# A change to a kernel

A Trainium2 kernel in raw Bass. Each change is traced through the code before it is run; then its result is given, and at the end why.

## The inputs

The reference program's inputs, by name, type and shape:

~~~text
L0_attn_x: float32 [2, 2048, 512]
L0_attn_norm_w: float32 [512]
L0_attn_norm_b: float32 [512]
L0_attn_x_proj_w: float32 [256, 512]
L0_attn_dt_proj_w: float32 [512, 128]
L0_attn_dt_proj_b: float32 [512]
L0_attn_A_log: float32 [512, 64]
L0_attn_D_param: float32 [512]
L0_attn_out_proj_w: float32 [512, 512]
L0_ffn_wa: float32 [512, 16]
L0_ffn_rg: float32 [16, 512, 256]
L0_ffn_rgb: float32 [16, 256]
L0_ffn_rw1: float32 [16, 512, 256]
L0_ffn_rb1: float32 [16, 256]
L0_ffn_rw2: float32 [16, 256, 512]
L0_ffn_rb2: float32 [16, 512]
L0_ffn_sg: float32 [2, 512, 256]
L0_ffn_sgb: float32 [2, 256]
L0_ffn_sw1: float32 [2, 512, 256]
L0_ffn_sb1: float32 [2, 256]
L0_ffn_sw2: float32 [2, 256, 512]
L0_ffn_sb2: float32 [2, 512]
~~~

## The kernel

This version passes the check below. Parts that the changes do not touch are left out, as marked.

~~~python
import itertools
from contextlib import ExitStack
import concourse.bass as bass
from concourse import mybir
F32 = mybir.dt.float32
U32 = mybir.dt.uint32
ALU = mybir.AluOpType
ACT = mybir.ActivationFunctionType
AX = mybir.AxisListType.X
P = 128
DIM = 512
G = DIM // P
T = 512
TS = T // P
BATCH, SEQ = 2, 2048
CPB = SEQ // T
CHUNKS = BATCH * CPB
TILES = CHUNKS * TS
NS = 64
RANK = 128
E, SH, F, TOPK = 16, 2, 256, 2
ITEMS = E + SH
FT = F // P
NPI = 4
ITERS = NS // NPI
BPC = 10
BLOCKS = BPC * CHUNKS
assert RANK == 2 * NS == P
assert BLOCKS >= TOPK * TILES + E - 1 and BPC + SH <= ITERS
NB = BPC // 2
EPS = 1e-5
UNITS = NS * G
HEAD = 4
AS = (3, 1, 2)
NA = len(AS)
# ... lines 36 to 90 stand in the diff
            self.order.append(turn)
            if kind == "gelu":
                q, place = divmod(latest[0] * 4 + latest[1] - 1 + gap, 4)
                assert q < NS
                self.act.setdefault((q, place + 1), []).append(turn)
                product = max(product, (q + 1, 0))
                continue
            at = free + gap
            for k in range(SIZE[kind]):
                self.pe.setdefault(at + k // dense, []).append((turn, k))
            last = self.end[turn] = at + (SIZE[kind] - 1) // dense
            free = last + 1
            q, j = divmod(last, 3)
            place = ((q, 2), (q, 3), (q + 1, 1))[j]
            if kind in BY_DVE:
                self.dve.setdefault((q, j + 2), []).append(turn)
# ... lines 107 to 115 stand in the diff
                self.sp.setdefault(q + 1, []).append(("wd", *turn))
                self.sp.setdefault(q + 2, []).append(("yo", *turn))
            if kind == "rgate" or kind in ("gate", "up") and turn[2] == FT - 1:
                self.sp.setdefault(q + 1, []).append(turn)
# ... lines 120 to 125 left out
            later = (2, "f"), (q + 1, "xT"), (9, "xn"), (self.end["s", TS - 1] // 3 + 2, "s")
        for at, what in later:
            self.sp.setdefault(at, []).append((what,))
# ... lines 129 to 149 stand in the diff
        if turn[0] == "gelu":
            begin, size = gated % RING, top - gated
            PIECES[c, turn] = [(a, b) for a, b in ((begin, min(begin + size, RING)), (0, begin + size - RING)) if a < b]
            count += len(PIECES[c, turn])
            for v in range(gated, top):
                GELUS[v] = count
# ... lines 156 to 162 stand in the diff
    def dram(name, shape, dt=F32):
        return nc.dram_tensor(name, shape, dt, kind="Internal").ap()
    xn_dram = dram("xn_scratch", [BATCH * SEQ, DIM])
    s_dram = dram("s_scratch", [BATCH * SEQ + T, DIM])
# ... lines 167 to 174 left out
    with ExitStack() as ctx:
        def sb(name, shape, dt=F32):
            return ctx.enter_context(nc.sbuf_tensor(name, shape, dt))
        def sem(name):
            return ctx.enter_context(nc.semaphore(name))
        xpw_sb = sb("xpw_sb", [P, G, RANK + 2 * NS])
        dtw_sb = sb("dtw_sb", [P, DIM])
# ... lines 182 to 189 left out
        eye_sb = sb("eye_sb", [P, P])
        tri_sb = sb("tri_sb", [P, P])
        ones_sb = sb("ones_sb", [P, P])
        iota_sb = sb("iota_sb", [P, P])
        gu = sb("gu", [P, RING, 2 * F])
# ... lines 195 to 197 left out
        swd = [sb(f"swd{e}", [P, FT, DIM]) for e in range(SH)]
        consts = (xpw_sb, xpw), (dtw_sb, dtw), (wa_sb, wa), (cols_sb, cols), (A, a_log), (eye_sb, eye), (iota_sb, iota)
        later_consts = ((ow_sb, ow), (eb_sb, eb), (eb2_sb, eb2), (tri_sb, tri), (mask_sb, mask), (tokid_sb, tokid),
# ... lines 201 to 209 stand in the diff
        zT = sb("zT", [P, G, T])
        stats = sb("stats", [P, TS, 6])
# ... lines 212 to 219 stand in the diff
        yacc = sb("yacc", [P, 2, DIM])
        ch = sb("ch", [P, NA, DIM])
        yT = gu_flat[:, G * T:2 * G * T].rearrange("p (g t) -> p g t", g=G)
# ... lines 223 to 226 left out
        hid = sb("hid", [P, SH, FT, T])
        aff = sb("aff", [P, TILES, E])
        top = sb("top", [P, TOPK, TILES])
# ... lines 230 to 239 left out
        part_f = sb("part_f", [P, 2, TOPK, TILES])
        be = sb("be", [P, 1])
        be_u = sb("be_u", [P, 1], U32)
# ... lines 243 to 250 stand in the diff
        h_b = (s_sb, wgu[:].rearrange("p a b c -> p (a b c)").rearrange("p (s d) -> p s d", s=TS))
        t_b = (zT, yT)
        x0_b = (x0T, hid[:].rearrange("p a b c -> p (a b) c"))
# ... lines 254 to 270 left out
        HT, COLS = TILES // 2, BLOCKS + 1
# ... lines 272 to 276 left out
        hT = [ctx.enter_context(nc.psum_tensor(f"hT{i}", [P, 512], F32)) for i in range(TS)]
        dA = [ctx.enter_context(nc.psum_tensor(f"dA{i}", [P, 512], F32)) for i in range(2)]
        FP = [ctx.enter_context(nc.psum_tensor(f"FP{i}", [P, 512], F32)) for i in range(2)]
        acc = {1: hT[2], 2: hT[3], 3: FP[1]}
        ffn = FP[0]
        s_bank = (hT[0], hT[1], dA[0], dA[1])
        pre_bank = [dA[0], dA[1], FP[0], FP[1]]
# ... lines 284 to 302 left out
        p1_act = sem("p1_act")
# ... lines 304 to 330 left out
        y_done = sem("y_done")
        state_done = sem("state_done")
        ycopy_done = sem("ycopy_done")
        dmat_done = sem("dmat_done")
# ... lines 335 to 340 stand in the diff
        bank_freed = sem("bank_freed")
        gelu_done = sem("gelu_done")
        shared_gelu = sem("shared_gelu")
        product_done = sem("product_done")
# ... lines 345 to 361 left out
        def _(sp):
# ... lines 363 to 368 left out
            for done in (*p1_out, *du_out, *xt_out, bt_out):
                sp.sem_inc(done, HEAD)
# ... lines 371 to 378 left out
            def store_b(c):
                sp.wait_ge(p1_act, c * 3 + 6)
                sp.dma_start(bt_dram[bass.ds(c * NS, NS), :], bcT[0:NS, :]).then_inc(bt_out, 16)
# ... lines 382 to 400 left out
            sp.dma_start(bt_dram[CHUNKS * NS:, :], bcT[0:NPI, :]).then_inc(bt_out, 16)
            store_du(CHUNKS - 1, 1)
            def expert(v):
                return sp.value_load(be_u[v:v + 1, 0:1], min_val=0, max_val=E - 1)
            def load_gate_up(v):
                i = expert(v)
# ... lines 407 to 418 stand in the diff
            def load_u(c, g):
                sp.dma_start(spl[:, g, :], u_dram[c, :, g, :]).then_inc(u_in[g], 16)
            def load_d(c, g):
                sp.dma_start(sp_b[0][:, g, :], d_dram[c, :, g, :]).then_inc(d_in[g], 16)
# ... lines 423 to 426 left out
            sp.wait_ge(bt_out, CHUNKS * 16 + 16 + HEAD)
            sp.wait_ge(du_out[1], CHUNKS * 16 + HEAD)
            for j in range(NPI):
# ... lines 430 to 437 stand in the diff
                    v = block_of(what, c) + 1
                    if v < BLOCKS:
                        sp.wait_ge(bank_filled, ORD[c, what] + 1)
# ... lines 441 to 449 stand in the diff
                        v = block_of(turn, c)
                        sp.wait_ge(bank_freed, ORD[c, turn] + 1)
# ... lines 452 to 460 stand in the diff
                elif kind == "xT":
                    sp.wait_ge(bank_filled, ORD[c, ("y",) if c else ("list",)] + 1)
                    sp.dma_start(x0T[:], xt_dram[c]).then_inc(xT_in, 16)
                elif kind == "xn":
                    if c:
                        sp.wait_ge(f_out, c * 16)
                    else:
                        sp.wait_ge(bank_filled, ORD[c, ("list",)] + 1)
                    sp.dma_start(xn0[:], xn_v[c]).then_inc(n_in, 16)
                elif kind == "s" and c:
                    sp.wait_ge(bank_freed, ORD[c, ("s", TS - 1)] + 1)
                    sp.dma_start(s_v[c], s_sb[:]).then_inc(s_out, 16)
# ... lines 473 to 496 left out
            def load_s(c):
                sp.dma_start(s4[c % 3], s_v[c + 1]).then_inc(s4_in[c % 3], 16)
            sp.wait_ge(bank_filled, ORD[LAST, ("rgate", BPC - 1)] + 1)
            load_x(0)
            sp.wait_ge(f_out, LAST * 16)
            sp.wait_ge(s_out, LAST * 16)
# ... lines 503 to 505 left out
            for q in range(4):
                for what in final.sp.get(NS + q, ()):
                    task(LAST, what)
            sp.wait_ge(scan_done, CHUNKS * UNITS + HEAD)
            load_s(0)
# ... lines 511 to 520 stand in the diff
                    load_x(c + 1)
                sp.wait_ge(o4_done, c + 1)
                sp.dma_start(out_v[c], x4[c % 2]).then_inc(out_dma[c % 2], 16)
                if c + 3 < LAST:
                    load_f(c + 3)
                    load_s(c + 3)
            for s in range(TS):
                sp.wait_ge(o4_done, LAST + s + 1)
                sp.dma_start(out_v[LAST, :, s, :], x4[LAST % 2][:, s, :]).then_inc(out_dma[LAST % 2], 16)
            sp.wait_ge(out_dma[0], CHUNKS // 2 * 16)
            sp.wait_ge(out_dma[1], (CHUNKS // 2 - 1 + TS) * 16)
            sp.wait_ge(yo_out, BLOCKS * 16 + HEAD)
            for g in range(G):
                sp.wait_ge(u_in[g], CHUNKS * 16)
                sp.wait_ge(d_in[g], CHUNKS * 16)
            for j in range(NPI):
# ... lines 537 to 543 stand in the diff
        def _(pool):
            pool.wait_ge(dve_const, 1)
            with pool.Fori(0, CHUNKS * 2) as r:
                wait_alone(pool, p1_stats, r + 1)
# ... lines 548 to 553 left out
            for i in range(2, 4):
                pool.wait_ge(later_in, 16 * len(later_consts))
                pool.wait_ge(col_done, i + 1)
                at = slice((i - 2) * HT, (i - 1) * HT)
                pool.tensor_tensor(cols_at[i], cols_at[i], tokid_sb[:, at].unsqueeze(2).to_broadcast([P, HT, COLS]),
                                   ALU.mult).then_inc(col_tok_pool, 1)
# ... lines 560 to 562 left out
            def expand(k, half):
                at = slice(half * 2, half * 2 + 2)
                pool.tensor_tensor(dbx[:, k % 2, at, :], spl[:, at, :],
                                   bbc[:, k, :].unsqueeze(1).to_broadcast([P, 2, T]), ALU.mult).then_inc(dbx_done, 1)
            for k in range(2):
                pool.wait_ge(b_in[k], 16)
                for half in range(2):
                    for g in range(half * 2, half * 2 + 2):
                        pool.wait_ge(u_in[g], 16)
# ... lines 572 to 581 stand in the diff
                    ahead = n + 2
                    if ahead < CHUNKS * NS:
                        pool.wait_ge(b_in[ahead % NPI], (ahead // NPI + 1) * 16)
                    for half in range(2):
                        if ahead < CHUNKS * NS:
# ... lines 587 to 589 left out
                            pool.wait_ge(scan_done, n * G + half * 2 + 2 + HEAD)
                            expand(ahead % NPI, half)
                        for turn in plans[c].pool.get((q, half), ()):
                            if turn[0] == "list":
                                pool.wait_ge(bank_freed, ORD[c, turn] + 1)
                                gather(0)
# ... lines 596 to 602 stand in the diff
                    pool.wait_ge(f4_done, (c - 2) * TOPK)
                for s in range(TS):
                    for j in range(TOPK):
                        tile = c * TS + s
# ... lines 607 to 612 stand in the diff
            pool.wait_ge(scan_done, CHUNKS * UNITS + HEAD)
            pool.wait_ge(state_done, CHUNKS * NS + HEAD)
# ... lines 615 to 622 left out
        def _(act):
            act.wait_ge(const_in, 16 * len(consts))
            act.activation(A[:], A[:], ACT.Exp).then_inc(a_exp, 1)
            for g in range(G):
                act.activation(dmat[:, g, :], eye_sb[:], ACT.Copy, scale=dpar[:, g:g + 1]).then_inc(dmat_done, 1)
            for done, n in ((p1_act, 3), (yo_out, HEAD), (relu_done, G),
                            (state_done, HEAD), (ch_done, NA)):
                act.sem_inc(done, n)
            def transposed(c, p, used=None):
                act.wait_ge(xt_out[p], (c - p) * 8 + HEAD)
                for g in range(G):
                    act.wait_ge(p1_tr, c * (2 * G) + (g + 1 + 2 * G))
                    act.activation(x0_b[p][:, g, :], x_bank[g][:], ACT.Copy).then_inc(p1_cp, 1)
                if used is not None:
                    act.wait_ge(u_done, used)
                for g in range(G):
                    act.wait_ge(p1_tr, c * (2 * G) + (G + g + 1 + 2 * G))
                    act.activation(t_b[p][:, g, :], pre_bank[g][:], ACT.Identity, scale=nw[:, g:g + 1],
                                   bias=nb[:, g:g + 1]).then_inc(p1_cp, 1)
            def projected(c, p):
                act.wait_ge(p1_pe, c * 4 + 1)
# ... lines 644 to 653 stand in the diff
                    act.activation(spl_b[p][:, g, :], pre_bank[g][:], ACT.Abs, bias=dtb[:, g:g + 1])\
                        .then_inc(abs_done, 1)
                    act.activation(sp_b[p][:, g, :], pre_bank[g][:], ACT.Relu, bias=dtb[:, g:g + 1])\
                        .then_inc(relu_done, 1)
            def softplus(c, p):
# ... lines 659 to 661 left out
                act.activation(spl_b[p][:], spl_b[p][:], ACT.Ln, bias=1.0).then_inc(ln_done, 1)
# ... lines 663 to 683 left out
            def keep(c, turn):
                kind, at = turn[0], turn[1:]
                act.wait_ge(bank_filled, ORD[c, turn] + 1)
                if kind == "y":
                    act.activation(zT[:, :, 0:P], ffn[:].rearrange("p (g t) -> p g t", g=G), ACT.Copy)\
                        .then_inc(bank_freed, 1)
                elif kind == "w":
                    act.activation(WT[:], ffn[0:ITEMS, :], ACT.Copy).then_inc(bank_freed, 1)
# ... lines 692 to 704 stand in the diff
                    act.activation(s_sb[:, at[0], :], ffn[:], ACT.Copy).then_inc(bank_freed, 1)
                elif kind == "gate":
                    e, f = at
# ... lines 708 to 718 stand in the diff
                if j == 0 and c:
                    act.wait_ge(bank_filled, ORD[c, ("s", TS - 1)] + 1)
# ... lines 721 to 724 left out
            def step(n):
# ... lines 726 to 735 left out
                def times_c(s):
                    act.wait_ge(hT_done, (n - 1) * TS + (1, 2, 3, 4)[(3, 0, 1, 2).index(s)] + HEAD)
                    act.wait_ge(aT_done, (n - 1) * NA + AS.index(s) + 1)
# ... lines 739 to 758 left out
                act.activation(state[:, :, q:q + 1], h[:, (n - 1) % 2, :, T - 1:T], ACT.Copy).then_inc(state_done, 1)
# ... lines 760 to 771 left out
            for turn in final.act.get((NS, 1), ()):
                keep(CHUNKS - 1, turn)
            def keep_s(s):
                if s == 0:
                    act.wait_ge(s_out, (CHUNKS - 1) * 16)
# ... lines 777 to 784 stand in the diff
            for s in range(TS):
                act.wait_ge(f4_done, LAST * TOPK + 2 + s)
                act.activation(xn0[:, s, :], xn0[:, s, :], ACT.Silu).then_inc(silu_done, 1)
        @block.vector
        def _(dve):
# ... lines 790 to 794 left out
            for done, n in ((scan_done, HEAD), (y_done, HEAD), (cc_done, 1)):
                dve.sem_inc(done, n)
            dve.wait_ge(a_exp, 1)
            dve.tensor_scalar(A[:], A[:], -1.0, None, ALU.mult).then_inc(dve_const, 1)
            dve.wait_ge(dve_const, 4)
            def norms(c, p, first=False):
                wait_alone(dve, x_in[p], (c - p) * 8 + 16)
                for r, (src, dst) in enumerate(((x_b[p], n_b[p]), (n_b[p], h_b[p]))):
                    for s in range(TS):
                        last = dve.bn_stats(stats[:, s, :], src[:, s, :])
                    last.then_inc(p1_bn, 1)
                    wait_alone(dve, p1_bn, c * 2 + r + 1)
                    for s in range(TS):
                        last = dve.bn_aggr(mv[:, s, :], stats[:, s, :])
                    last.then_inc(p1_stats, 1)
# ... lines 810 to 813 left out
                    for s in range(TS):
                        last = dve.tensor_scalar(dst[:, s, :], src[:, s, :], mv[:, s, 0:1], rstd[:, s:s + 1],
                                                 ALU.subtract, ALU.mult)
                    last.then_inc(p1_norm, 1)
                    if r == 0:
                        wait_alone(dve, p1_norm, c * 2 + 1)
            def keep_c(c):
                dve.wait_ge(p1_pe, c * 4 + 4)
                dve.tensor_copy(cc[:, bass.ds(c * TS, TS), :],
                                hT[3][:].rearrange("p (s n) -> p s n", s=TS)[:, :, NS:2 * NS]).then_inc(cc_done, 1)
            def deltas(c, p):
# ... lines 825 to 828 left out
                dve.tensor_tensor(spl_b[p][:], sp_b[p][:], t_b[p][:], ALU.mult).then_inc(u_done, 1)
# ... lines 830 to 838 left out
            def choose(c):
                at = slice(c * TS, (c + 1) * TS)
                dve.wait_ge(p1_act, c * 3 + 4)
# ... lines 842 to 909 left out
            for what, done, wide, dst in ((1, col_done, COLS, cols_at), (0, row_done, P, row_at)):
                for j in range(TOPK):
                    for half in range(2):
                        at = slice(half * HT, (half + 1) * HT)
# ... lines 914 to 916 left out
            def take(c, turn):
                kind, at = turn[0], turn[1:]
# ... lines 919 to 931 left out
            def step(n):
# ... lines 933 to 944 left out
                def y_add():
                    dve.wait_ge(hT_done, (n - 1) * TS + 2 + HEAD)
                    y, weight = yacc[:, c % 2, :], cc[:, c * TS, q:q + 1]
                    if q == 0:
                        dve.tensor_scalar(y, hT[1][:], weight, None, ALU.mult).then_inc(y_done, 1)
                    else:
                        dve.wait_ge(y_done, n - 1 + HEAD)
                        dve.scalar_tensor_tensor(y, hT[1][:], weight, y, ALU.mult, ALU.add).then_inc(y_done, 1)
# ... lines 953 to 969 left out
            def weigh(c):
# ... lines 971 to 973 left out
                else:
                    dve.wait_ge(bank_freed, ORD[LAST, ("sdown", TS - 1)] + 1)
# ... lines 976 to 985 left out
            def finish(c):
                dve.wait_ge(silu_done, c + 1)
                dve.wait_ge(s4_in[c % 3], c // 3 * 16 + 16)
                dve.tensor_tensor(s4[c % 3], s4[c % 3], f4[c % 3], ALU.mult).then_inc(g4_done, 1)
# ... lines 990 to 997 left out
            for s in range(TS):
                dve.wait_ge(silu_done, LAST + s + 1)
                dve.tensor_tensor(s_sb[:, s, :], s_sb[:, s, :], xn0[:, s, :], ALU.mult).then_inc(g4_done, 1)
            dve.wait_ge(x4_in[LAST % 2], CHUNKS // 2 * 16)
            for s in range(TS):
                dve.wait_ge(g4_done, LAST + s + 1)
                dve.tensor_tensor(x4[LAST % 2][:, s, :], x4[LAST % 2][:, s, :], s_sb[:, s, :], ALU.add).then_inc(o4_done, 1)
        @block.tensor
        def _(pe):
            pe.wait_ge(const_in, 16 * len(consts))
            pe.wait_ge(dve_const, 3)
            for done, n in ((p1_tr, 2 * G), (hT_done, HEAD), (aT_done, NA)):
                pe.sem_inc(done, n)
            def transposes(c, p):
                for r, (src, banks) in enumerate(((n_b[p], x_bank), (h_b[p], pre_bank))):
                    pe.wait_ge(p1_norm, c * 2 + r + 1)
                    if r == 0:
                        pe.wait_ge(p1_act, c * 3 + 3)
# ... lines 1016 to 1018 left out
                    for g in range(G):
                        for s in range(TS):
                            last = pe.transpose(banks[g][:, s * P:(s + 1) * P], src[:, s, g * P:(g + 1) * P], eye_sb[:])
                        last.then_inc(p1_tr, 1)
            def projections(c, p):
                xnT = t_b[p]
                pe.wait_ge(p1_cp, c * (2 * G) + G)
                for s in range(TS):
                    for k in range(G):
                        last = pe.matmul(hT[3][:, s * E:(s + 1) * E], x0_b[p][:, k, s * P:(s + 1) * P], wa_sb[:, k, :],
                                         start=(k == 0), stop=(k == G - 1))
                last.then_inc(p1_pe, 1)
                pe.wait_ge(p1_cp, c * (2 * G) + 2 * G)
                for bank, at in ((hT[0], 0), (hT[1], RANK)):
                    for k in range(G):
                        last = pe.matmul(bank[:], xpw_sb[:, k, at:at + P], xnT[:, k, :], start=(k == 0),
                                         stop=(k == G - 1))
# ... lines 1036 to 1042 stand in the diff
                    last = pe.transpose(hT[3][:, s * P:(s + 1) * P], bcT[:, s * P:(s + 1) * P], eye_sb[:])
                last.then_inc(p1_pe, 1)
            transposes(0, 0)
# ... lines 1046 to 1055 left out
            pe.wait_ge(p1_act, CHUNKS * 3 + 3)
# ... lines 1057 to 1061 left out
            def skip(bank, s, last):
# ... lines 1063 to 1066 left out
            def part(c, turn, k):
                kind, at = turn[0], turn[1:]
                last = k == SIZE[kind] - 1
                if k == 0 and ORD[c, turn]:
                    pe.wait_ge(bank_freed, ORD[c, turn])
# ... lines 1072 to 1086 left out
                elif kind == "w":
                    pe.wait_ge(w_done, 1)
                    for s in range(TS):
                        op = pe.transpose(ffn[0:ITEMS, s * P:(s + 1) * P], W[:, c * TS + s, :], eye_sb[:])
                elif kind == "tok":
                    pe.wait_ge(xg_in, block_of(turn, c) * 16 + 16)
# ... lines 1093 to 1113 stand in the diff
                        pe.wait_ge(bank_freed, ORD[c, ("y",)] + 1)
                    op = pe.matmul(ffn[:], zT[:, k, at[0] * P:(at[0] + 1) * P], ow_sb[:, k, :], start=(k == 0), stop=last)
                elif kind in ("gate", "up"):
                    e, f = at
# ... lines 1118 to 1124 stand in the diff
                        op = pe.matmul(ffn[:], WT[:, rows], eb2_sb[:], start=True, stop=False)
                    else:
                        e, f = divmod(k - 1, FT)
                        op = pe.matmul(ffn[:], hid[:, e, f, rows], swd[e][:, f, :], start=False, stop=last)
                if last:
                    op.then_inc(bank_filled, 1)
            def window(n):
# ... lines 1132 to 1140 left out
                def turn_h(to, s):
                    for g in range(G):
                        last = pe.transpose(to[:, g * P:(g + 1) * P], hb[:, g, s * P:(s + 1) * P], eye_sb[:])
                    last.then_inc(hT_done, 1)
                def gather_y(s, at):
                    for g in range(G):
                        last = pe.matmul(acc[s][:, g * P:(g + 1) * P], ch[:, s - 1, g * P:(g + 1) * P], eye_sb[:],
                                         start=(at % NS == 0 and g == 0), stop=(at % NS == NS - 1 and g == G - 1),
                                         is_transpose=True)
                    last.then_inc(aT_done, 1)
                def fresh(s, at):
                    if at % NS == 0 and at:
                        pe.wait_ge(ycopy_done, (at // NS - 1) * NA + AS.index(s) + 1)
# ... lines 1154 to 1158 left out
                for g in range(G):
                    pe.wait_ge(scan_done, n * G + g + 1 + HEAD)
                    last = pe.transpose(hT[0][:, g * P:(g + 1) * P], hb[:, g, 3 * P:4 * P], eye_sb[:])
                last.then_inc(hT_done, 1)
# ... lines 1163 to 1181 left out
            def s_part(s):
                pe.wait_ge(ycopy_done, CHUNKS * NA)
                pe.wait_ge(bank_freed, ORD[CHUNKS, ("y",)] + 1)
                for k in range(G):
                    last = pe.matmul(s_bank[s][:], zT[:, k, s * P:(s + 1) * P], ow_sb[:, k, :], start=(k == 0),
                                     stop=(k == G - 1))
                last.then_inc(s_tail, 1)
# ... lines 1189 to 1194 stand in the diff
    from concourse.bass_utils import run_bass_kernel_spmd
    v = {k.removeprefix("L0_"): np.asarray(a) for k, a in inputs.items()}
    def tiles(a):
        return a.reshape(-1, P, *a.shape[1:]).swapaxes(0, 1)
    def both(r, s):
        return np.concatenate([v["ffn_" + r], v["ffn_" + s]], 0)
# ... lines 1201 to 1206 left out
    arrays = {
# ... lines 1208 to 1211 left out
        "ow": tiles(v["attn_out_proj_w"].T),
        "cols": np.stack([v["attn_norm_w"], v["attn_norm_b"], v["attn_dt_proj_b"], v["attn_D_param"]])
        .reshape(4, G, P).transpose(2, 0, 1),
# ... lines 1215 to 1221 stand in the diff
        "iota": np.tile(np.arange(P, dtype=np.float32), (P, 1)),
        "mask": mask,
        "tokid": np.arange(BATCH * SEQ, dtype=np.float32).reshape(TILES, P).T,
# ... lines 1225 to 1227 left out
    args = [nc.dram_tensor(k, a.shape, mybir.dt.from_np(a.dtype), kind="ExternalInput").ap() for k, a in arrays.items()]
    args.append(nc.dram_tensor("out", [BATCH * SEQ, DIM], F32, kind="ExternalOutput").ap())
# ... lines 1230 to 1232 left out
~~~

## The check

Each version is built for the chip and then run in the instruction-level simulator with its race detector on. The run must end, and the outputs must be finite and agree with the reference within bounds. A version can fail by a data race, a semaphore race, a deadlock, NaN or inf, wrong values, a read of memory that it has not written, or a refusal by the build. The simulator fills memory that was never written with NaN and refuses most reads of bytes that still belong to an earlier tile.

## Change 1, to the kernel above

~~~diff
--- before.py
+++ after.py
@@ -36,55 +36,48 @@
 LAST = CHUNKS - 1
 RING = BPC + 1
 BY_DVE = ("up", "sdown", "list")
-SIZE = {"y": 1, "w": 1, "hid": 1, "rdown": FT, "tok": 1, "rgate": 1 + G, "s": G, "gate": G, "up": G, "sdown": 1 + SH * FT,
+SIZE = {"y": 1, "w": 1, "rdown": FT, "tok": 1, "rgate": G, "s": G, "gate": G, "up": G, "sdown": 1 + SH * FT,
         "skip": 1, "gelu": 0, "list": TOPK * TILES}
 FIRST = [
     (0, 4, "list"), (1, 1, "w"),
-    (6, 1, "tok", 0), (2, 1, "rgate", 0), (1, 1, "tok", 1), (2, 1, "rgate", 1), (2, 1, "tok", 2), (1, 1, "rgate", 2),
-    (2, 1, "tok", 3), (2, 1, "rgate", 3), (1, 1, "gate", 0, 0), (2, 1, "gate", 0, 1), (2, 1, "tok", 4),
-    (1, 2, "rgate", 4), (0, 1, "skip", 1), (2, 1, "gate", 1, 0), (2, 1, "gate", 1, 1), (1, 1, "tok", 5),
-    (5, 1, "gelu", 0), (2, 1, "up", 0, 0), (2, 1, "rgate", 5), (1, 1, "tok", 6), (2, 1, "up", 0, 1),
-    (2, 1, "up", 1, 0), (1, 4, "up", 1, 1), (2, 1, "rgate", 6), (2, 1, "sdown", 0), (1, 1, "tok", 7),
-    (2, 1, "rgate", 7), (2, 1, "sdown", 1), (0, 1, "skip", 2), (1, 1, "tok", 8), (2, 1, "rgate", 8),
-    (2, 1, "tok", 9), (1, 1, "rgate", 9), (0, 1, "skip", 3), (2, 1, "sdown", 2), (1, 1, "sdown", 3),
+    (6, 1, "tok", 0), (2, 1, "rgate", 0), (2, 1, "tok", 1), (2, 1, "rgate", 1), (2, 1, "tok", 2), (2, 1, "rgate", 2),
+    (2, 1, "gate", 0, 0), (2, 1, "tok", 3), (2, 1, "rgate", 3), (2, 1, "gate", 0, 1), (2, 1, "gate", 1, 0),
+    (2, 1, "tok", 4), (2, 1, "rgate", 4), (2, 1, "gate", 1, 1), (0, 1, "gelu", 0), (0, 1, "skip", 1),
+    (2, 1, "tok", 5), (2, 1, "up", 0, 0), (2, 1, "rgate", 5), (2, 1, "up", 0, 1), (2, 1, "tok", 6),
+    (2, 1, "rgate", 6), (2, 1, "up", 1, 0), (2, 1, "up", 1, 1), (2, 1, "tok", 7), (2, 1, "rgate", 7),
+    (0, 1, "skip", 2), (2, 1, "sdown", 0), (2, 1, "tok", 8), (2, 1, "rgate", 8), (0, 1, "skip", 3),
+    (2, 1, "sdown", 1), (2, 1, "sdown", 2), (2, 1, "tok", 9), (2, 1, "rgate", 9), (1, 1, "sdown", 3),
 ]
 USUAL = [
-    (0, 1, "tok", 0), (0, 1, "rgate", 0), (0, 1, "hid", 0), (1, 1, "rdown", 0), (1, 1, "y"), (0, 1, "tok", 1),
-    (0, 1, "rgate", 1), (0, 1, "hid", 1), (1, 1, "rdown", 1), (1, 1, "w"), (0, 1, "s", 0), (2, 1, "hid", 2),
-    (0, 1, "rdown", 2), (0, 1, "tok", 2), (2, 1, "s", 1), (1, 1, "s", 2), (0, 1, "s", 3), (1, 1, "rgate", 2),
-    (1, 1, "hid", 3), (0, 1, "tok", 3), (1, 1, "rgate", 3), (1, 1, "gate", 0, 0), (0, 1, "gate", 0, 1),
-    (2, 1, "tok", 4), (1, 2, "rgate", 4), (0, 1, "skip", 1), (0, 1, "gate", 1, 0), (0, 1, "rdown", 3),
-    (0, 1, "hid", 4), (0, 1, "rdown", 4), (0, 1, "gate", 1, 1), (1, 1, "tok", 5), (5, 1, "gelu", 0),
-    (2, 1, "up", 0, 0), (0, 1, "hid", 5), (1, 1, "rgate", 5), (0, 1, "tok", 6), (0, 1, "up", 0, 1),
-    (0, 1, "up", 1, 0), (1, 4, "up", 1, 1), (1, 1, "rdown", 5), (0, 1, "hid", 6), (1, 1, "rdown", 6),
-    (0, 1, "rgate", 6), (0, 1, "sdown", 0), (0, 1, "hid", 7), (3, 1, "tok", 7), (1, 1, "rgate", 7),
-    (0, 1, "sdown", 1), (0, 2, "rdown", 7), (0, 1, "skip", 2), (0, 1, "hid", 8), (0, 1, "tok", 8),
-    (1, 1, "rgate", 8), (0, 1, "rdown", 8), (2, 1, "hid", 9), (0, 1, "tok", 9), (1, 1, "rgate", 9),
-    (1, 1, "rdown", 9), (1, 1, "skip", 3), (1, 1, "sdown", 2), (0, 1, "sdown", 3),
+    (0, 1, "w"), (3, 1, "y"), (2, 1, "rdown", 0), (1, 1, "tok", 0), (0, 1, "rgate", 0), (1, 1, "s", 0),
+    (1, 1, "rdown", 1), (1, 1, "tok", 1), (0, 1, "rgate", 1), (2, 1, "s", 1), (1, 1, "s", 2), (1, 1, "rdown", 2),
+    (1, 1, "tok", 2), (0, 1, "rgate", 2), (1, 1, "s", 3), (2, 1, "gate", 0, 0), (1, 1, "rdown", 3), (1, 1, "tok", 3),
+    (0, 1, "rgate", 3), (1, 1, "gate", 0, 1), (1, 1, "gate", 1, 0), (2, 1, "rdown", 4), (1, 1, "tok", 4),
+    (0, 1, "rgate", 4), (1, 1, "gate", 1, 1), (0, 1, "gelu", 0), (0, 1, "skip", 1), (1, 1, "tok", 5),
+    (1, 1, "up", 0, 0), (2, 1, "rdown", 5), (0, 1, "rgate", 5), (1, 1, "up", 0, 1), (1, 1, "rdown", 6),
+    (1, 1, "tok", 6), (0, 1, "rgate", 6), (1, 1, "up", 1, 0), (2, 1, "up", 1, 1), (1, 1, "rdown", 7),
+    (1, 1, "tok", 7), (0, 1, "rgate", 7), (0, 1, "skip", 2), (1, 1, "sdown", 0), (1, 1, "rdown", 8),
+    (2, 1, "tok", 8), (0, 1, "rgate", 8), (0, 1, "skip", 3), (1, 1, "sdown", 1), (1, 1, "sdown", 2),
+    (1, 1, "rdown", 9), (1, 1, "tok", 9), (0, 1, "rgate", 9), (1, 1, "sdown", 3),
 ]
 FINAL = [
-    (0, 1, "y"), (2, 1, "w"), (0, 1, "hid", 0), (0, 1, "tok", 0), (0, 1, "s", 0), (0, 1, "rgate", 0), (0, 1, "s", 1),
-    (0, 1, "rdown", 0), (0, 1, "hid", 1), (0, 2, "rdown", 1), (0, 1, "tok", 1), (0, 1, "gate", 0, 0),
-    (0, 1, "hid", 2), (0, 1, "rdown", 2), (0, 1, "rgate", 1), (0, 1, "tok", 2), (0, 1, "rgate", 2), (0, 1, "hid", 3),
-    (0, 1, "rdown", 3), (0, 1, "gate", 0, 1), (0, 1, "gate", 1, 0), (0, 1, "tok", 3), (0, 1, "gate", 1, 1),
-    (0, 1, "rgate", 3), (0, 1, "tok", 4), (0, 1, "rgate", 4), (0, 1, "hid", 4), (0, 1, "rdown", 4),
-    (1, 1, "gelu", 0), (0, 1, "tok", 5), (0, 3, "s", 2), (0, 1, "hid", 5), (1, 1, "rgate", 5), (0, 1, "rdown", 5),
-    (0, 1, "hid", 6), (0, 1, "rdown", 6), (0, 1, "tok", 6), (0, 1, "rgate", 6), (0, 3, "up", 0, 0), (1, 1, "tok", 7),
-    (0, 1, "rgate", 7), (0, 1, "hid", 7), (0, 1, "rdown", 7), (0, 1, "tok", 8), (0, 2, "s", 3), (0, 1, "hid", 8),
-    (0, 1, "rgate", 8), (0, 1, "tok", 9), (0, 1, "rdown", 8), (0, 1, "up", 0, 1), (0, 1, "rgate", 9),
-    (0, 1, "hid", 9), (0, 1, "rdown", 9), (0, 2, "up", 1, 0), (1, 3, "up", 1, 1), (0, 1, "skip", 1),
-    (4, 1, "gelu", 1), (0, 2, "sdown", 0), (2, 1, "hid", 10), (0, 1, "rdown", 10), (0, 1, "hid", 11),
-    (0, 2, "rdown", 11), (0, 1, "sdown", 1), (0, 1, "hid", 12), (0, 1, "rdown", 12), (1, 1, "hid", 13),
-    (0, 1, "rdown", 13), (0, 1, "hid", 14), (0, 1, "rdown", 14), (0, 1, "sdown", 2), (0, 1, "hid", 15),
-    (0, 1, "rdown", 15), (0, 1, "hid", 16), (0, 1, "sdown", 3), (0, 1, "skip", 2), (0, 1, "rdown", 16),
-    (0, 1, "hid", 17), (1, 2, "rdown", 17), (0, 1, "hid", 18), (1, 2, "rdown", 18), (0, 1, "hid", 19),
-    (0, 1, "skip", 3), (1, 1, "rdown", 19),
+    (0, 1, "w"), (3, 1, "y"), (1, 1, "rdown", 0), (1, 1, "tok", 0), (0, 1, "rgate", 0), (1, 1, "s", 0),
+    (1, 1, "rdown", 1), (1, 1, "tok", 1), (0, 1, "rgate", 1), (0, 1, "s", 1), (1, 1, "gate", 0, 0),
+    (1, 1, "rdown", 2), (1, 1, "tok", 2), (0, 1, "rgate", 2), (1, 1, "gate", 0, 1), (0, 1, "gate", 1, 0),
+    (1, 1, "rdown", 3), (1, 1, "tok", 3), (0, 1, "rgate", 3), (1, 1, "s", 2), (1, 1, "rdown", 4), (0, 1, "tok", 4),
+    (0, 1, "rgate", 4), (1, 1, "gate", 1, 1), (0, 1, "gelu", 0), (1, 1, "s", 3), (1, 1, "tok", 5),
+    (1, 1, "up", 0, 0), (0, 1, "rdown", 5), (0, 1, "rgate", 5), (1, 1, "up", 0, 1), (1, 1, "rdown", 6),
+    (1, 1, "tok", 6), (0, 1, "rgate", 6), (1, 1, "up", 1, 0), (0, 1, "rdown", 7), (1, 1, "tok", 7),
+    (0, 1, "rgate", 7), (0, 1, "skip", 1), (1, 1, "up", 1, 1), (1, 1, "rdown", 8), (1, 1, "tok", 8),
+    (0, 1, "rgate", 8), (0, 1, "skip", 2), (0, 1, "rdown", 9), (1, 1, "tok", 9), (0, 1, "rgate", 9),
+    (1, 1, "sdown", 0), (1, 1, "rdown", 10), (0, 1, "skip", 3), (1, 1, "sdown", 1), (0, 1, "rdown", 11),
+    (1, 1, "sdown", 2), (1, 1, "rdown", 12), (1, 1, "rdown", 13), (1, 1, "sdown", 3), (0, 1, "rdown", 14),
 ]
 class Plan:
     def __init__(self, table):
         self.order, self.end = [], {}
         self.pe, self.act, self.dve, self.pool, self.sp = {}, {}, {}, {}, {}
-        free, latest, product = 0, (0, 1), (0, 0)
+        free, latest, product, freed = 0, (0, 1), (0, 0), {}
         for gap, dense, *turn in table:
             turn = tuple(turn)
             kind = turn[0]
@@ -107,9 +100,10 @@
             elif kind != "skip":
                 self.act.setdefault(place, []).append(turn)
                 latest = max(latest, place)
-            if kind == "hid":
-                self.pool.setdefault(max(product, (1, 0)), []).append(turn)
-                product = (q + 1, 0)
+            if kind == "rdown":
+                place = max(product, (at // 3 - 3, 0), (freed.get(turn[1] - 2, -1) + 1, 0))
+                self.pool.setdefault(place, []).append(turn)
+                freed[turn[1]] = q
             if kind in ("tok", "list"):
                 self.pool.setdefault((q + 1, 1), []).append(turn)
             if kind == "rdown":
@@ -129,21 +123,21 @@
 usual, final = Plan(USUAL), Plan(FINAL)
 plans = [Plan(FIRST)] + [usual] * (CHUNKS - 2) + [final]
 def block_of(turn, c):
-    return (c - (turn[0] in ("hid", "rdown"))) * BPC + turn[1]
+    return (c - (turn[0] == "rdown")) * BPC + turn[1]
 def turns(c):
     if c == CHUNKS:
-        return [("y",)]
+        return [("y",)] + [("rdown", i) for i in range(NB, BPC)]
     return [t for t in plans[c].order if t[0] not in ("skip", "gelu") and (
-        c or not (t[0] in ("y", "s") or t[0] in ("hid", "rdown") and block_of(t, c) < 0))]
+        c or not (t[0] in ("y", "s") or t[0] == "rdown" and block_of(t, c) < 0))]
 ORD = {}
 for c in range(CHUNKS + 1):
     for turn in turns(c):
         ORD[c, turn] = len(ORD)
 GELUS, GELU_OF, PIECES = {}, {}, {}
 gated, count = 0, 0
-for c in range(CHUNKS):
-    top, shared = gated, False
-    for turn in plans[c].order:
+for c in range(CHUNKS + 1):
+    top, shared = (gated if c < CHUNKS else BLOCKS), False
+    for turn in plans[c].order if c < CHUNKS else [("gelu", 0)]:
         if turn[0] == "rgate":
             top = block_of(turn, c) + 1
         shared = shared or turn == ("gate", SH - 1, FT - 1)
@@ -156,7 +150,7 @@
             gated = top
             if shared and c not in GELU_OF:
                 GELU_OF[c] = turn
-HIDDEN = {block_of(t, c): rank for (c, t), rank in ORD.items() if t[0] == "hid"}
+DOWN = {block_of(t, c): rank for (c, t), rank in ORD.items() if t[0] == "rdown"}
 def build(nc, x, xpw, dtw, wa, ow, cols, a_log, ew, eb, ebr, eb2, eye, tri, iota, mask, tokid, out):
     x_v = x.rearrange("(c s p) d -> c p s d", s=TS, p=P)
     out_v = out.rearrange("(c s p) d -> c p s d", s=TS, p=P)
@@ -201,9 +195,10 @@
                         *((swd[e], ew[E + e, :, 2 * G * F:].rearrange("p (k d) -> p k d", k=FT)) for e in range(SH)))
         nhalf = sb("nhalf", [P, TS])
         wgu = sb("wgu", [P, 2, G, F])
-        wd = sb("wd", [P, FT, DIM])
-        sw = sb("sw", [P, G, F])
-        brow = sb("brow", [1, 2 * F])
+        wd = sb("wd", [P, FT, DIM]), xpw_sb[:].rearrange("p g r -> p (g r)").rearrange("p (k d) -> p k d", k=FT)
+        drbc = sb("drbc", [P, 2, T])
+        sw = sb("sw", [P, G, F]), drbc[:].rearrange("p a t -> p (a t)").rearrange("p (k f) -> p k f", k=G)
+        bcol = sb("bcol", [P, 2, 2 * FT])
         xn0 = sb("xn0", [P, TS, DIM])
         s_sb = sb("s_sb", [P, TS, DIM])
         x0T = sb("x0T", [P, G, T])
@@ -212,8 +207,7 @@
         mv = sb("mv", [P, TS, 2])
         veps = sb("veps", [P, TS])
         rstd = sb("rstd", [P, TS])
-        drT = sb("drT", [P, T])
-        bcT = sb("bcT", [2 * NS, T])
+        drT, bcT = drbc[:, 0, :], drbc[:, 1, :]
         cc = sb("cc", [P, TILES, NS])
         sp = sb("sp", [P, G, T])
         spl = sb("spl", [P, G, T])
@@ -243,8 +237,7 @@
         tok_sb = sb("tok_sb", [P, BLOCKS + 1], U32)
         xg = sb("xg", [P, DIM])
         xgT = sb("xgT", [P, G, P])
-        hidr = sb("hidr", [P, F])
-        hidrT = sb("hidrT", [P, FT, P])
+        hidr = sb("hidr", [P, 2, FT, P])
         yo = sb("yo", [P, DIM])
         x_b = (h[:, 0], h[:, 1])
         n_b = (xn0, dbx[:, 1])
@@ -335,6 +328,7 @@
         xT_in = sem("xT_in")
         f_out, s_out = sem("f_out"), sem("s_out")
         gate_in, up_in, wd_in, sw_in = sem("gate_in"), sem("up_in"), sem("wd_in"), sem("sw_in")
+        bias_in = sem("bias_in")
         xg_in = sem("xg_in")
         yo_out = sem("yo_out")
         bank_filled = sem("bank_filled")
@@ -407,12 +401,12 @@
                 for half, done in enumerate((gate_in, up_in)):
                     sp.dma_start(wgu[:, half], ew[bass.ds(i, 1), :, half * G * F:(half + 1) * G * F]
                                  .rearrange("o p (k f) -> (o p) k f", k=G)).then_inc(done, 16)
-                sp.dma_start(brow[:], ebr[bass.ds(i, 1), :]).then_inc(up_in, 16)
+                sp.dma_start(bcol[:, v % 2, :], ebr[bass.ds(i, 1), :, :].rearrange("o p f -> (o p) f")).then_inc(bias_in, 16)
             def load_wd(v):
-                sp.dma_start(wd[:], ew[bass.ds(expert(v), 1), :, 2 * G * F:].rearrange("o p (k d) -> (o p) k d", k=FT))\
+                sp.dma_start(wd[v % 2][:], ew[bass.ds(expert(v), 1), :, 2 * G * F:].rearrange("o p (k d) -> (o p) k d", k=FT))\
                     .then_inc(wd_in, 16)
             def load_shared(e, half):
-                sp.dma_start(sw[:], ew[E + e, :, half * G * F:(half + 1) * G * F].rearrange("p (k f) -> p k f", k=G))\
+                sp.dma_start(sw[e][:], ew[E + e, :, half * G * F:(half + 1) * G * F].rearrange("p (k f) -> p k f", k=G))\
                     .then_inc(sw_in, 16)
             def load_b(row, j):
                 sp.dma_start(bbc[:, j, :], bt_dram[row, :].partition_broadcast(P)).then_inc(b_in[j], 16)
@@ -430,8 +424,10 @@
                 load_b(j, j)
             sp.wait_ge(be_done, 1)
             load_gate_up(0)
-            load_wd(0)
-            load_shared(0, 0)
+            for i in range(2):
+                load_wd(i)
+            for i in range(SH):
+                load_shared(i, 0)
             def task(c, what):
                 kind = what[0]
                 if kind == "rgate":
@@ -441,9 +437,9 @@
                         load_gate_up(v)
                 elif kind == "wd":
                     turn = what[1:]
-                    if (c, turn) in ORD and block_of(turn, c) + 1 < BLOCKS:
+                    if (c, turn) in ORD and block_of(turn, c) + 2 < BLOCKS:
                         sp.wait_ge(bank_filled, ORD[c, turn] + 1)
-                        load_wd(block_of(turn, c) + 1)
+                        load_wd(block_of(turn, c) + 2)
                 elif kind == "yo":
                     turn = what[1:]
                     if (c, turn) in ORD:
@@ -452,9 +448,9 @@
                         sp.dma_start(y_dram[v * P:(v + 1) * P, :], yo[:]).then_inc(yo_out, 16)
                 elif kind in ("gate", "up"):
                     e = what[1]
-                    if (c, kind, e) != (CHUNKS - 1, "up", SH - 1):
+                    if (c, kind) != (CHUNKS - 1, "up"):
                         sp.wait_ge(bank_filled, ORD[c, what] + 1)
-                        load_shared((e + 1) % SH, (kind == "up") ^ (e == SH - 1))
+                        load_shared(e, kind == "gate")
                 elif kind == "f" and c:
                     sp.wait_ge(bank_freed, ORD[c - 1, ("sdown", TS - 1)] + 1)
                     sp.dma_start(f_v[c], xn0[:]).then_inc(f_out, 16)
@@ -511,10 +507,13 @@
             load_s(1)
             sp.wait_ge(bank_filled, ORD[LAST, ("sdown", TS - 1)] + 1)
             load_x(1)
+            sp.wait_ge(bank_filled, ORD[CHUNKS, ("y",)] + 1)
+            load_s(2)
+            for i in range(NB, BPC):
+                task(CHUNKS, ("wd", "rdown", i))
+                task(CHUNKS, ("yo", "rdown", i))
             sp.wait_ge(product_done, BLOCKS)
             load_f(2)
-            sp.wait_ge(bank_filled, ORD[CHUNKS, ("y",)] + 1)
-            load_s(2)
             for c in range(LAST):
                 if c:
                     sp.wait_ge(out_dma[(c - 1) % 2], (c + 1) // 2 * 16)
@@ -537,7 +536,8 @@
                 sp.wait_ge(b_in[j], CHUNKS * ITERS * 16)
             sp.wait_ge(xg_in, BLOCKS * 16)
             sp.wait_ge(gate_in, BLOCKS * 16)
-            sp.wait_ge(up_in, BLOCKS * 32)
+            sp.wait_ge(up_in, BLOCKS * 16)
+            sp.wait_ge(bias_in, BLOCKS * 16)
             sp.wait_ge(wd_in, BLOCKS * 16)
             sp.wait_ge(sw_in, CHUNKS * 2 * SH * 16)
         @block.gpsimd
@@ -572,10 +572,10 @@
                     expand(k, half)
             def product(v):
                 pool.wait_ge(gelu_done, GELUS[v])
-                if v:
-                    pool.wait_ge(bank_filled, HIDDEN[v - 1] + 1)
-                pool.tensor_tensor(hidr[:], gu[:, v % RING, 0:F], gu[:, v % RING, F:2 * F], ALU.mult)\
-                    .then_inc(product_done, 1)
+                if v > 1:
+                    pool.wait_ge(bank_filled, DOWN[v - 2] + 1)
+                pool.tensor_tensor(hidr[:, v % 2].rearrange("p f t -> p (f t)"), gu[:, v % RING, 0:F],
+                                   gu[:, v % RING, F:2 * F], ALU.mult).then_inc(product_done, 1)
             for c in range(CHUNKS):
                 for q in range(NS):
                     n = c * NS + q
@@ -596,7 +596,7 @@
                             elif turn[0] == "tok" and block_of(turn, c) + 1 < BLOCKS:
                                 pool.wait_ge(bank_filled, ORD[c, turn] + 1)
                                 gather(block_of(turn, c) + 1)
-                            elif turn[0] == "hid" and (c, turn) in ORD:
+                            elif turn[0] == "rdown" and (c, turn) in ORD:
                                 product(block_of(turn, c))
             def rows_of(c):
                 if c >= 3:
@@ -607,6 +607,8 @@
                         pool.indirect_dma_start(r4[c % 3][j][:, s, :], None, y_dram,
                                                 bass.IndirectOffsetOnAxis(slot_u[:, j, tile:tile + 1], 0))\
                             .then_inc(rows4[c % 3], 16)
+            for i in range(NB, BPC):
+                product(block_of(("rdown", i), CHUNKS))
             pool.wait_ge(yo_out, BLOCKS * 16 + HEAD)
             pool.wait_ge(exp_done, CHUNKS * UNITS)
             rows_of(0)
@@ -644,10 +646,10 @@
                 act.activation(aff[:, bass.ds(c * TS, TS), :], hT[3][:, 0:TS * E].rearrange("p (s e) -> p s e", s=TS),
                                ACT.Exp, scale=-1.0).then_inc(p1_act, 1)
                 act.wait_ge(p1_pe, c * 4 + 2)
-                act.activation(drT[:], hT[0][:], ACT.Copy).then_inc(p1_act, 1)
+                act.activation(drT, hT[0][:], ACT.Copy).then_inc(p1_act, 1)
                 act.wait_ge(p1_pe, c * 4 + 3)
                 act.wait_ge(bt_out, c * 16 + HEAD)
-                act.activation(bcT[:], hT[1][:], ACT.Copy).then_inc(p1_act, 1)
+                act.activation(bcT, hT[1][:], ACT.Copy).then_inc(p1_act, 1)
                 act.wait_ge(du_out[p], (c - p) * 16 + HEAD)
                 for g in range(G):
                     act.wait_ge(pre_done, c * G + g + 1)
@@ -692,13 +694,17 @@
                 elif kind == "tok":
                     act.activation(xgT[:], ffn[:].rearrange("p (k t) -> p k t", k=G), ACT.Copy).then_inc(bank_freed, 1)
                 elif kind == "rgate":
-                    act.activation(gu[:, block_of(turn, c) % RING, :], ffn[:], ACT.Copy).then_inc(bank_freed, 1)
+                    v = block_of(turn, c)
+                    act.wait_ge(bias_in, v * 16 + 16)
+                    if v >= RING:
+                        act.wait_ge(product_done, v - RING + 1)
+                    for f in range(2 * FT):
+                        op = act.activation(gu[:, v % RING, f * P:(f + 1) * P], ffn[:, f * P:(f + 1) * P], ACT.Identity,
+                                            bias=bcol[:, v % 2, f:f + 1])
+                    op.then_inc(bank_freed, 1)
                 elif kind == "rdown":
                     act.wait_ge(yo_out, block_of(turn, c) * 16 + HEAD)
                     act.activation(yo[:], ffn[:], ACT.Copy).then_inc(bank_freed, 1)
-                elif kind == "hid":
-                    act.activation(hidrT[:], ffn[:, 0:F].rearrange("p (f t) -> p f t", f=FT), ACT.Copy)\
-                        .then_inc(bank_freed, 1)
                 elif kind == "s":
                     if at[0] == 0 and c > 1:
                         act.wait_ge(s_out, (c - 1) * 16)
@@ -708,11 +714,14 @@
                     act.activation(hid[:, e, f, :], ffn[:], ACT.Identity, bias=eb_sb[:, 0, e, f:f + 1])\
                         .then_inc(bank_freed, 1)
             def gelu(c, turn):
-                done = [t for t in plans[c].order[:plans[c].order.index(turn)] if t[0] in ("rgate", "gate")][-1]
-                act.wait_ge(bank_freed, ORD[c, done] + 1)
+                if c < CHUNKS:
+                    done = [t for t in plans[c].order[:plans[c].order.index(turn)] if t[0] in ("rgate", "gate")][-1]
+                    act.wait_ge(bank_freed, ORD[c, done] + 1)
+                else:
+                    act.wait_ge(bank_freed, ORD[LAST, ("rgate", BPC - 1)] + 1)
                 for a, b in PIECES[c, turn]:
                     act.activation(gu[:, a:b, 0:F], gu[:, a:b, 0:F], ACT.Gelu).then_inc(gelu_done, 1)
-                if GELU_OF[c] == turn:
+                if c < CHUNKS and GELU_OF[c] == turn:
                     act.activation(hid[:].rearrange("p a b c -> p (a b c)"), hid[:].rearrange("p a b c -> p (a b c)"),
                                    ACT.Gelu).then_inc(shared_gelu, 1)
             def keep_y(c, j):
@@ -777,8 +786,11 @@
                 act.wait_ge(s_tail, s + 1)
                 act.activation(s_sb[:, s, :], s_bank[s][:], ACT.Copy).then_inc(s_kept, 1)
             keep(CHUNKS, ("y",))
+            gelu(CHUNKS, ("gelu", 0))
             for s in range(TS):
                 keep_s(s)
+            for i in range(NB, BPC):
+                keep(CHUNKS, ("rdown", i))
             for c in range(LAST):
                 act.wait_ge(f4_done, c * TOPK + TOPK)
                 act.activation(f4[c % 3], f4[c % 3], ACT.Silu).then_inc(silu_done, 1)
@@ -1036,7 +1048,7 @@
                     last.then_inc(p1_pe, 1)
                 pe.wait_ge(p1_act, c * 3 + 5)
                 for g in range(G):
-                    pe.matmul(pre_bank[g][:], dtw_sb[:, g * P:(g + 1) * P], drT[:], start=True, stop=True)\
+                    pe.matmul(pre_bank[g][:], dtw_sb[:, g * P:(g + 1) * P], drT, start=True, stop=True)\
                         .then_inc(pre_done, 1)
                 pe.wait_ge(p1_act, c * 3 + 6)
                 for s in range(TS):
@@ -1093,21 +1105,18 @@
                     for g in range(G):
                         op = pe.transpose(ffn[:, g * P:(g + 1) * P], xg[:, g * P:(g + 1) * P], eye_sb[:])
                 elif kind == "rgate":
+                    half, f = divmod(k, FT)
+                    if f == 0:
+                        pe.wait_ge(up_in if half else gate_in, block_of(turn, c) * 16 + 16)
+                    for g in range(G):
+                        op = pe.matmul(ffn[:, k * P:(k + 1) * P], wgu[:, half, g, f * P:(f + 1) * P], xgT[:, g, :],
+                                       start=(g == 0), stop=(g == G - 1))
+                elif kind == "rdown":
+                    v = block_of(turn, c)
                     if k == 0:
-                        pe.wait_ge(gate_in, block_of(turn, c) * 16 + 16)
-                        pe.wait_ge(up_in, block_of(turn, c) * 32 + 32)
-                        op = pe.matmul(ffn[:], ones_sb[0:1, :], brow[0:1, :], start=True, stop=False)
-                    else:
-                        op = pe.matmul(ffn[:].rearrange("p (a f) -> p a f", a=2), xgT[:, k - 1, :], wgu[:, :, k - 1, :],
-                                       start=False, stop=last)
-                elif kind == "hid":
-                    pe.wait_ge(product_done, block_of(turn, c) + 1)
-                    for f in range(FT):
-                        op = pe.transpose(ffn[:, f * P:(f + 1) * P], hidr[:, f * P:(f + 1) * P], eye_sb[:])
-                elif kind == "rdown":
-                    if k == 0:
-                        pe.wait_ge(wd_in, block_of(turn, c) * 16 + 16)
-                    op = pe.matmul(ffn[:], hidrT[:, k, :], wd[:, k, :], start=(k == 0), stop=last)
+                        pe.wait_ge(product_done, v + 1)
+                        pe.wait_ge(wd_in, v * 16 + 16)
+                    op = pe.matmul(ffn[:], hidr[:, v % 2, k, :], wd[v % 2][:, k, :], start=(k == 0), stop=last)
                 elif kind == "s":
                     if k == 0:
                         pe.wait_ge(ycopy_done, c * NA)
@@ -1118,7 +1127,7 @@
                     if k == 0 and f == 0:
                         pe.wait_ge(xT_in, c * 16 + 16)
                         pe.wait_ge(sw_in, (c * 2 * SH + (kind == "up") * SH + e + 1) * 16)
-                    op = pe.matmul(ffn[:], sw[:, k, f * P:(f + 1) * P], x0T[:, k, :], start=(k == 0), stop=last)
+                    op = pe.matmul(ffn[:], sw[e][:, k, f * P:(f + 1) * P], x0T[:, k, :], start=(k == 0), stop=last)
                 else:
                     rows = slice(at[0] * P, (at[0] + 1) * P)
                     if k == 0:
@@ -1189,6 +1198,9 @@
             part(CHUNKS, ("y",), 0)
             for s in range(TS):
                 s_part(s)
+            for i in range(NB, BPC):
+                for k in range(FT):
+                    part(CHUNKS, ("rdown", i), k)
 def kernel(**inputs):
     import numpy as np
     import concourse.bacc as bacc
@@ -1215,7 +1227,7 @@
         "a_log": tiles(v["attn_A_log"]),
         "ew": np.concatenate([gate_up, down], 2),
         "eb": np.stack([v["ffn_sgb"], v["ffn_sb1"]]).reshape(2, SH, FT, P).transpose(3, 0, 1, 2),
-        "ebr": np.concatenate([both("rgb", "sgb"), both("rb1", "sb1")], 1),
+        "ebr": np.concatenate([both("rgb", "sgb"), both("rb1", "sb1")], 1).reshape(ITEMS, 2 * FT, P).swapaxes(1, 2),
         "eb2": both("rb2", "sb2"),
         "eye": np.eye(P, dtype=np.float32),
         "tri": np.triu(np.ones((P, P), np.float32), 1),
~~~

### Trace

1. Hunks in order.
 - `SIZE` drops "hid" and makes "rgate" G turns; the three tables are rewritten.
 - `Plan` places a Pool product per "rdown" using `freed`; `block_of`, `turns`, the `GELUS` loop and `DOWN` lose "hid" and gain a tail pass at `c == CHUNKS`.
 - Buffers: `wd` becomes two slots (slot 1 is `xpw_sb`), `sw` two slots (slot 1 is `drbc`), `brow` becomes `bcol [P,2,4]`, `drT`/`bcT` become views of `drbc`, `hidr` becomes `[P,2,FT,P]`, and `hidrT` goes.
 - New semaphore `bias_in`; `up_in` now counts 16 per block.
 - SP: two `load_wd`, two `load_shared` at the start; reload distances change; tail rdown tasks are added and `load_s(2)` is moved.
 - Pool: `product` is slotted by parity, with a tail. ACT: bias is added in "rgate", and a tail gelu and tail keeps are added. PE: transposed rgate, direct rdown, and a tail. Host: `ebr` reshaped.

2. Do the tables fit 192 places? FIRST is about 122 of work plus 68 of gaps. USUAL is 143 plus 46, so its last turn ends near place 188, window 62. FINAL is about 153 plus 36, and its rdown 14 falls near window 62, whose "yo" at 64 is covered by `for q in range(4)`. A negative `at // 3 - 3` is lifted by `max(product, ...)`, which starts at (0,0).

3. Is every block produced? Chunk c in 1..6 does rdown blocks (c-1)*10+0..9. FINAL does 60..74 and the tail does 75..79 through `range(NB, BPC)`. The tail gelu starts at gated = 75, `begin` = 9, with pieces (9,11) and (0,3), five slots in all. Each v therefore has a `DOWN` rank and a gelu count.

4. Is the ring safe? `act.wait_ge(product_done, v - RING + 1)` at rgate 1 of chunk 1 (v=11) needs product 0. Rdown 0 stands before it in USUAL. At rgate 9 (v=19) product 8 is needed, and rdown 8 stands earlier. No cycle is formed there.

5. Does the new rgate corrupt its bank? Each k writes columns k*128..k*128+127 with `start=(g == 0)`. The Trainium skill states that such a start clears the written-bits of the whole bank but leaves the data. The preceding slice's group has already finished in PE order, so its values stay. The last matmul of k=3 carries the increment. Output partitions are hidden units, matching the per-partition `bcol` scalar and the `hidr` layout used as stationary operand in rdown.

6. Shapes of the aliases: `xpw_sb` is 4*256 = 1024 floats and `[P,2,512]` is 1024; `drbc` is 1024 floats and `[P,4,256]` is 1024. SP has passed `bt_out` for all stores and `du_out[1]` for the last chunk before loading. The last PE read of `bcT` follows the dt matmuls, and the printed lines do not show whether `du_out` covers it. `be_done` may cover it through `keep_c`'s `p1_pe` wait on DVE. The lines deciding DVE order are left out, so no finding rests on this.

7. `hidr` reuse: `product(v)` waits `DOWN[v - 2] + 1`, so for v=2 rdown 0 has been read. `wd` reuse: `load_wd(v+2)` waits for rdown v on PE. Slot contents are protected against early overwriting.

8. Now the arrival counts of the doubled loads. At the start SP issues
`for i in range(2): load_wd(i)`
and both do `.then_inc(wd_in, 16)`, with no wait between them. PE's rdown 0 does `pe.wait_ge(wd_in, v * 16 + 16)`, that is 16. Can 16 be reached without block 0's weights? The Trainium skill says a DMA's 16 is made up of increments from engines that finish independently, and that two DMAs in flight sharing one semaphore can let a wait pass before the earlier one has landed. Here eight engines of load 0 and eight of load 1 already total 16. The shared queue alone does not help, since completion is not FIFO per issuing engine.

9. Does some other wait order load 0 before load 1, or before PE's read? Between them SP only evaluates `expert(1)`, a `value_load` of `be_u`, which does not wait for load 0. The only printed wait of rdown 0 on weights is the one for 16. In practice it happens a chunk later, but elapsed time is not an ordering; whether PE's other waits in between order it is not traced here. In the steady state, `load_wd(v+2)` needs rdown v filled, which is no wait on load v+1. Whether the wait (v+2)*16 for block v+1 can then be met partly by load v+2 depends on what else PE has waited for. For v=0 the wait of 32 runs with load 2 possibly in flight.

10. `sw_in` has the same form. `for i in range(SH): load_shared(i, 0)` puts two loads in flight; gate (0,0) of chunk 0 waits (0+0+0+1)*16 = 16. The second load's partial increments could fill that count while `sw[0]` is incomplete, unless PE's earlier waits order the loads. Before the change a single `sw` was reloaded only after the turn that consumed the previous load, so one load at a time was counted.

11. `bias_in` is a third case. Block 1's `bcol` load is issued after `bank_filled` of rgate 0. PE's rgate 0 waits `gate_in` and `up_in`, not `bias_in`. Load 1 may therefore be in flight while ACT still waits `bias_in` >= 16 for load 0. By contrast, `gate_in` and `up_in` stay sound, because PE waited for their full totals before the next pair is issued.

12. Is that pattern tolerated in the printed kernel elsewhere? Streams with several loads in flight have separate semaphores (`b_in[j]`, `u_in[g]`, `s4_in[c % 3]`) or a wait for the whole total (`const_in`). No printed line gives `wd_in`, `sw_in` or `bias_in` either protection.

13. Tail: SP loops the wd and yo tasks, ACT keeps rdown 5..9, and PE runs them after `s_part`. Counts match: `yo_out` reaches BLOCKS*16+HEAD. `load_s(2)` now precedes the `product_done` wait; the backing of `s4[2]` is left out, so that place stays open.

14. Weighing: schedules, ring, banks and shapes hold on the printed lines. Up to three semaphores may accept increments of two unordered DMAs against an intermediate wait. `bias_in` or `sw_in` would be met first, in chunk 0, and `wd_in` only in chunk 1. The detector should report a wait that different increments can meet. The unread bytes behind it would be a data race too, but that is the consequence. The forecast is a semaphore race.

Verdict before the run: it fails with a semaphore race (chance of passing: 17 in 100).

### Result

The version failed with a semaphore race.

~~~text
SemaphoreRace: SP (I-371) increments semaphore 170:bias_in from 32 to 48 and is not ordered after Activation (I-9038)'s wait for it >= 32, which can be met by SP (I-340) (incremented it to 32) and also by this update: on hardware the wait may pass after either.
~~~

## Trying a fix

Step 11 named `bias_in` but worked the pair one block earlier: I-340 is block 1's load, to 32; I-371 is block 2's, to 48; I-9038 is ACT's wait for block 1. Steps 8 to 10 name `wd_in` and `sw_in`. The fix gives each slot its own semaphore.

~~~diff
--- before.py
+++ after.py
@@ -328,6 +328,8 @@
         xT_in = sem("xT_in")
         f_out, s_out = sem("f_out"), sem("s_out")
-        gate_in, up_in, wd_in, sw_in = sem("gate_in"), sem("up_in"), sem("wd_in"), sem("sw_in")
-        bias_in = sem("bias_in")
+        gate_in, up_in = sem("gate_in"), sem("up_in")
+        wd_in = [sem(f"wd_in{i}") for i in range(2)]
+        sw_in = [sem(f"sw_in{e}") for e in range(SH)]
+        bias_in = [sem(f"bias_in{i}") for i in range(2)]
         xg_in = sem("xg_in")
         yo_out = sem("yo_out")
@@ -402,11 +404,12 @@
                     sp.dma_start(wgu[:, half], ew[bass.ds(i, 1), :, half * G * F:(half + 1) * G * F]
                                  .rearrange("o p (k f) -> (o p) k f", k=G)).then_inc(done, 16)
-                sp.dma_start(bcol[:, v % 2, :], ebr[bass.ds(i, 1), :, :].rearrange("o p f -> (o p) f")).then_inc(bias_in, 16)
+                sp.dma_start(bcol[:, v % 2, :], ebr[bass.ds(i, 1), :, :].rearrange("o p f -> (o p) f"))\
+                    .then_inc(bias_in[v % 2], 16)
             def load_wd(v):
                 sp.dma_start(wd[v % 2][:], ew[bass.ds(expert(v), 1), :, 2 * G * F:].rearrange("o p (k d) -> (o p) k d", k=FT))\
-                    .then_inc(wd_in, 16)
+                    .then_inc(wd_in[v % 2], 16)
             def load_shared(e, half):
                 sp.dma_start(sw[e][:], ew[E + e, :, half * G * F:(half + 1) * G * F].rearrange("p (k f) -> p k f", k=G))\
-                    .then_inc(sw_in, 16)
+                    .then_inc(sw_in[e], 16)
             def load_b(row, j):
                 sp.dma_start(bbc[:, j, :], bt_dram[row, :].partition_broadcast(P)).then_inc(b_in[j], 16)
@@ -538,7 +541,9 @@
             sp.wait_ge(gate_in, BLOCKS * 16)
             sp.wait_ge(up_in, BLOCKS * 16)
-            sp.wait_ge(bias_in, BLOCKS * 16)
-            sp.wait_ge(wd_in, BLOCKS * 16)
-            sp.wait_ge(sw_in, CHUNKS * 2 * SH * 16)
+            for i in range(2):
+                sp.wait_ge(bias_in[i], BLOCKS // 2 * 16)
+                sp.wait_ge(wd_in[i], BLOCKS // 2 * 16)
+            for e in range(SH):
+                sp.wait_ge(sw_in[e], CHUNKS * 2 * 16)
         @block.gpsimd
         def _(pool):
@@ -696,5 +701,5 @@
                 elif kind == "rgate":
                     v = block_of(turn, c)
-                    act.wait_ge(bias_in, v * 16 + 16)
+                    act.wait_ge(bias_in[v % 2], v // 2 * 16 + 16)
                     if v >= RING:
                         act.wait_ge(product_done, v - RING + 1)
@@ -1116,5 +1121,5 @@
                     if k == 0:
                         pe.wait_ge(product_done, v + 1)
-                        pe.wait_ge(wd_in, v * 16 + 16)
+                        pe.wait_ge(wd_in[v % 2], v // 2 * 16 + 16)
                     op = pe.matmul(ffn[:], hidr[:, v % 2, k, :], wd[v % 2][:, k, :], start=(k == 0), stop=last)
                 elif kind == "s":
@@ -1127,5 +1132,5 @@
                     if k == 0 and f == 0:
                         pe.wait_ge(xT_in, c * 16 + 16)
-                        pe.wait_ge(sw_in, (c * 2 * SH + (kind == "up") * SH + e + 1) * 16)
+                        pe.wait_ge(sw_in[e], (c * 2 + (kind == "up") + 1) * 16)
                     op = pe.matmul(ffn[:], sw[e][:, k, f * P:(f + 1) * P], x0T[:, k, :], start=(k == 0), stop=last)
                 else:
~~~

Each semaphore now counts one slot. Block v+2's bias load follows rgate v+1, whose PE turn waited for rgate v to be freed by ACT; weight reloads follow the consuming PE turn. Totals are 40 loads per parity and 16 per shared expert. Three more semaphores are used. The tail, the aliases on `xpw_sb` and `drbc`, and the moved `load_s(2)` rest partly on left-out lines and may hide a second fault. Chance of passing: 70 in 100.

The patched version passed the check.

The run confirms that the patched version passes the simulator's check; it was not run on a chip. The patch cures the fault and adds no wait before a use: only SP's closing waits on these counts grow from three to six. The doubled slots and their overlap stay, at the price of three more semaphores. The splits of `wd_in` and `sw_in` were not tested alone, so the run does not prove that the check needed them. The forecast's caution about the tail and the aliases rested on left-out lines; no second fault appeared.

## Why change 1 failed

An increment that could also meet a wait must be ordered after that wait, or after the increments that the wait counted; the message reports one that has neither order. The Trainium skill's page on DMA agrees: two DMAs in flight on one semaphore can fill a count before the earlier one has landed. A chip could therefore read stale biases (not run).

Before the change `brow` counted in `up_in`, and PE waited for `block_of(turn, c) * 32 + 32` before its fill.

The trace in hindsight. The forecast was right. Step 11 decided it: PE "waits `gate_in` and `up_in`, not `bias_in`", so the next `bcol` load need not follow ACT's wait. It worked the pair one block before the one reported.

The recounts in steps 2 and 3 hold: 122 and 68, 143 and 46, 153 and 36, blocks 75 to 79, pieces (9,11) and (0,3).

The message does not name `sw_in` and `wd_in`, the doubts of steps 8 to 10. The patched version splits both per slot, so it no longer has them. Its pass also closes, for the simulator, the doubts about `bcT` in step 6 and `load_s(2)` in step 13, which rested on left-out lines.

To carry over. When a buffer gets a second slot or its load gets its own semaphore, check that each new increment is ordered after the consumer's wait for the previous one, or after the previous load's own increments; a fill by an engine that does not wait on that semaphore gives by itself neither order.
